# A change to a kernel

A Trainium2 kernel in raw Bass. Each change is traced through the code before it is run; then its result is given, and at the end why.

## The inputs

From the reference program:

~~~python
kernel_name = 'mk_adj_resnorm_d1_adj_r2_5a28fe'
_drawn_inputs = setup_inputs
def setup_inputs(seed: int=0):
    np.random.seed(seed)
    _w = jnp.asarray
    def _rec_inputs():
        import jax
        import jax.numpy as jnp
        _gk = jax.random.key(seed)
        x = 7.22e-05 + 1 * jax.random.normal(jax.random.fold_in(_gk, 1), (128, 128, 512), jnp.float32)
        _a = jax.random.bernoulli(jax.random.fold_in(_gk, 2), 0.125, (128, 128, 128))
        _a = jnp.logical_or(_a, jnp.swapaxes(_a, -1, -2))
        _a = jnp.logical_or(_a, jnp.eye(128, dtype=bool))
        _af = _a.astype(jnp.float32)
        _af = _af * jax.random.uniform(jax.random.fold_in(_gk, 3), (128, 128, 128), jnp.float32, 0.05, 4.42607)
        adj = _af
        return (x, adj)
    x, adj = _rec_inputs()
    def _L0_gnn_setup():
        import jax, jax.numpy as jnp
        import numpy as np
        NUM_HEADS = 16
        key = jax.random.key(seed)
        ks = jax.random.split(key, 7)
        B, N, D = (16, 256, 512)
        return {'x': jax.random.normal(ks[0], (B, N, D), dtype=jnp.float32), 'spatial_encoding': jax.random.normal(ks[1], (B, N, N), dtype=jnp.float32), 'edge_encoding': jax.random.normal(ks[2], (B, N, N), dtype=jnp.float32), 'Wq': jax.random.normal(ks[3], (D, D), dtype=jnp.float32) * D ** (-0.5), 'Wk': jax.random.normal(ks[4], (D, D), dtype=jnp.float32) * D ** (-0.5), 'Wv': jax.random.normal(ks[5], (D, D), dtype=jnp.float32) * D ** (-0.5), 'Wo': jax.random.normal(ks[6], (D, D), dtype=jnp.float32) * D ** (-0.5)}
    _L0_gnn_all = _L0_gnn_setup()
    _L0_gnn_in = {k: v for k, v in _L0_gnn_all.items() if k in ('Wq', 'Wk', 'Wv', 'Wo')}
    del _L0_gnn_all
    return {'x': x, 'adj': adj, 'L0_gnn_Wq': _L0_gnn_in['Wq'], 'L0_gnn_Wk': _L0_gnn_in['Wk'], 'L0_gnn_Wv': _L0_gnn_in['Wv'], 'L0_gnn_Wo': _L0_gnn_in['Wo']}
def setup_inputs(seed=0):
    import zlib
    import numpy as np
    out = dict(_drawn_inputs(seed))
    spreads = {}
    factors = {}
    for name, (base, spread) in spreads.items():
        noise = np.random.default_rng([zlib.crc32(name.encode()), seed]).standard_normal(out[name].shape)
        drawn = base * np.exp(spread * noise) if base else spread * noise
        out[name] = jnp.asarray(drawn.astype(out[name].dtype))
    for name, factor in factors.items():
        out[name] = (out[name] * factor).astype(out[name].dtype)
    return out
~~~

## The kernel

This version passes the check below. Parts that the changes do not touch are left out, as marked.

~~~python
from contextlib import ExitStack
import concourse.bass as bass
from concourse import mybir
F32 = mybir.dt.float32
F32R = mybir.dt.float32r
ALU = mybir.AluOpType
ACT = mybir.ActivationFunctionType
AX = mybir.AxisListType
P = 128
GRAPHS = 128
NODES = 128
D = 512
HEADS = 16
HD = D // HEADS
CH = D // P
TILES = CH
TH = HEADS // TILES
GG = 4
GROUPS = GRAPHS // GG
PHASES = GROUPS * TILES
PAIR = 2
BANKS = 3
BLOCK = 32
BLOCKS = NODES // BLOCK
SCALE = float(D) ** -0.5
# ... lines 26 to 29 left out
WEIGHT = {"q": 0, "k": 1, "v": 2, "o": 3}
# ... lines 31 to 33 left out
        [("k", 0, 1), ("q", 0, 1), ("v", 2, 1), ("o", 2, -1)]]
FIRST_PLAN = [[("q", 1, 0), ("v", 0, 0), ("v", 1, 0), ("v", 2, 0)],
              [("k", 2, 0), ("q", 2, 0), ("v", 3, 0), ("v", 0, 1)],
# ... lines 37 to 49 stand in the diff
    if f < 0:
        plan, g = BEFORE, 0
    elif f == PHASES:
        plan = AFTER
    elif g == GROUPS - 1:
        plan = LAST_PLAN[t]
    else:
        plan = PLAN[t] if g else FIRST_PLAN[t]
    return [(kind, g + ahead, index) for kind, index, ahead in plan if g + ahead >= 0]
def count(kind, g, index):
    return GG * g + index + 1
def bank_uses():
    uses = [use for f in range(-1, PHASES) for use in slots(f)]
    return uses + [use for use in slots(PHASES) if use[2] != 1]
USES = bank_uses()
USE = {use: u for u, use in enumerate(USES)}
def o_slot(g, tile):
    return tile + TILES * (g % PAIR) if tile < TILES - 1 else tile
def window_chunk(f):
    g, t = f // TILES, f % TILES
# ... lines 70 to 78 left out
def build(nc, xt_d, x_d, adj_d, wq_d, wk_d, wv_d, wo_d, out_d, blocks_d):
    ctx = ExitStack()
    with ctx:
# ... lines 82 to 85 left out
        def sem(name):
            return ctx.enter_context(nc.semaphore(name))
        w_hi = sb("w_hi", [P, 4, CH, D], F32R)
        w_lo = sb("w_lo", [P, 4, CH, D], F32R)
        xt_raw = sb("xt_raw", [P, 2, 512])
# ... lines 91 to 94 left out
        v_sb = sb("v_sb", [P, PAIR, GG, D])
        x_sb = sb("x_sb", [P, GG, D])
        adj_sb = sb("adj_sb", [P, PAIR, GG, NODES])
        neg_a = sb("neg_a", [P, GG, TH, NODES])
        e_sb = sb("e_sb", [P, GG, TH, NODES])
        e_b = sb("e_b", [P, GG * TH * NODES])
        e_t = sb("e_t", [P, GG * TH * NODES])
# ... lines 102 to 105 left out
        ident = sb("ident", [P, P])
        constants = sb("constants", [P, 5])
        ones, eps, minus_half, one_and_half, minus_one = (constants[:, c:c + 1] for c in range(5))
        neg_max = sb("neg_max", [P, GG, TH])
        neg_min = sb("neg_min", [P, GG, TH])
        abs_max = sb("abs_max", [P, GG, TH])
        sums = sb("sums", [P, GG, TH])
        recip = sb("recip", [P, GG, TH])
        nonzero = sb("nonzero", [P, GG, TH])
        r_inv = sb("r_inv", [P, GG, TH])
        ln_stats = sb("ln_stats", [P, 2, 6])
        mean_var = sb("mean_var", [P, GG, 2])
        ln_tmp = sb("ln_tmp", [P, 7])
        rstd = sb("rstd", [P, GG])
        shift = sb("shift", [P, GG])
        last_mean_var = sb("last_mean_var", [P, GG, 2])
        two_tmp = sb("two_tmp", [P, 7, 2])
        two_constants = sb("two_constants", [P, 4, 2])
        last_rstd = sb("last_rstd", [P, GG])
        last_shift = sb("last_shift", [P, GG])
# ... lines 126 to 132 stand in the diff
        consts = sem("consts")
        CONSTS = 11
        w_loaded = {(kind, c): sem(f"w{kind}_loaded{c}") for kind in ORDER for c in range(CH)}
        w_hi_done = sem("w_hi_done")
        w_lo_done = sem("w_lo_done")
        wo_lo_done = sem("wo_lo_done")
# ... lines 139 to 144 stand in the diff
        xt_hi_done = sem("xt_hi_done")
        xt0_lo_done = sem("xt0_lo_done")
        xt_lo_done = sem("xt_lo_done")
        made = {kind: sem(f"{kind}_made") for kind in "qkvo"}
# ... lines 149 to 152 left out
        biased = sem("biased")
        min_done = sem("min_done")
        abs_done = sem("abs_done")
        exp_done = sem("exp_done")
        transposed = sem("transposed")
        saved = [sem(f"saved{half}") for half in range(2)]
# ... lines 159 to 164 stand in the diff
        r_done = sem("r_done")
        normalised = sem("normalised")
        o_copied = sem("o_copied")
        values_copied = sem("values_copied")
        last_added = sem("last_added")
        last_lo_done = sem("last_lo_done")
        o_hi_done = sem("o_hi_done")
        o_lo_done = sem("o_lo_done")
        added = sem("added")
        stats_done = sem("stats_done")
        mean_done = sem("mean_done")
        pool_step = sem("pool_step")
# ... lines 177 to 194 stand in the diff
            def stage_w(kind, c):
                sp.dma_start(w_stage[kind][:, c], {"q": wq_d, "v": wv_d, "o": wo_d}[kind][:, c]
                             ).then_inc(w_loaded[kind, c], 16)
            def stage_chunk(g, c):
                sp.dma_start(xt_stage[g, c], xt_d[g, c]).then_inc(xt_staged[g, c], 16)
            def load_chunk(chunk):
# ... lines 201 to 203 left out
                if g > 2 or c >= 2:
                    before = CH * g + c - 2
                    sp.wait_ge(xt_hi_done, before + 1)
                    sp.wait_ge(xt_lo_done, before + 1 - CH)
                sp.dma_start(xt_raw[:, c % 2, :], xt_d[g, c]).then_inc(xt_loaded[c % 2], 16)
            def store(n):
                g, i = n // GG, n % GG
                if n >= 0:
                    sp.wait_ge(normed, n + 1)
# ... lines 213 to 219 stand in the diff
                    sp.wait_ge(wo_lo_done, CH)
# ... lines 221 to 226 stand in the diff
                    rows = slice(BLOCK * a, BLOCK * (a + 1))
                    sp.dma_start(blocks_d[f % 2, a, :, half].rearrange("(b j) c -> j b c", b=BLOCKS),
                                 blocks_half[rows, half]).then_inc(saved[half], 16)
            def move_blocks(f):
                for half in range(2):
                    sp.wait_ge(saved[half], 16 * BLOCKS * (f + 1))
                if f:
                    sp.wait_ge(values_done, f)
                else:
                    sp.wait_ge(xt_lo_done, CH)
                sp.dma_start(e_t[:, :].rearrange("p (a c) -> p a c", a=BLOCKS),
                             blocks_d[f % 2].rearrange("a p m c -> p a (m c)")).then_inc(moved, 16)
# ... lines 239 to 244 left out
            sp.dma_start(adj_sb[:, 0], adj_d[0]).then_inc(adj_loaded[0], 16)
            for c in range(CH):
                stage_chunk(1, c)
            for c in range(CH):
                stage_w("o", c)
            for f in range(PHASES):
# ... lines 251 to 256 stand in the diff
                if t == 0 and g + 1 < GROUPS:
# ... lines 258 to 275 stand in the diff
            pool.memset(ones, 1.0).then_inc(consts, 1)
            pool.memset(eps, EPS).then_inc(consts, 1)
            pool.memset(minus_half, -0.5).then_inc(consts, 1)
# ... lines 279 to 283 left out
            pool.affine_select(out=ident[:, :], in_=ident[:, :], compare_op=ALU.not_equal, fill=1.0,
# ... lines 285 to 288 left out
            def chunk_lo(chunk):
                if chunk:
                    g, c = chunk
                    pool.wait_ge(xt_hi_done, CH * g + c + 1)
                    rest(xt_lo[:, g % PAIR, c, :], xt_raw[:, c % 2, :], xt_hi[:, g % PAIR, c, :]).then_inc(xt_lo_done, 1)
            def add(f, s):
                todo = slots(f)
# ... lines 296 to 314 stand in the diff
                if n > 1:
                    pool.wait_ge(rstd_done, n - 1)
                pool.wait_ge(mean_done, n)
                pool.tensor_tensor(ve, mean_var[:, i, 1:2], eps, ALU.add).then_inc(pool_step, 1)
                pool.tensor_tensor(minus_mean, mean_var[:, i, 0:1], minus_one, ALU.mult).then_inc(pool_step, 1)
                own(1)
                pool.tensor_tensor(y, ve, minus_half, ALU.pow).then_inc(pool_step, 1)
                own(3)
                pool.tensor_tensor(vy, ve, y, ALU.mult).then_inc(pool_step, 1)
                own(4)
                pool.tensor_tensor(vyy, vy, y, ALU.mult).then_inc(pool_step, 1)
                own(5)
                pool.tensor_tensor(half, vyy, minus_half, ALU.mult).then_inc(pool_step, 1)
                own(6)
                pool.tensor_tensor(left, half, one_and_half, ALU.add).then_inc(pool_step, 1)
                own(7)
                pool.tensor_tensor(rstd[:, i:i + 1], y, left, ALU.mult).then_inc(pool_step, 1)
                own(8)
                pool.tensor_tensor(shift[:, i:i + 1], minus_mean, rstd[:, i:i + 1], ALU.mult).then_inc(rstd_done, 1)
            def ln_two(g, half, call):
# ... lines 335 to 343 left out
                pool.wait_ge(rstd_done, n)
                pool.wait_ge(mean_done, n + 2)
                pool.tensor_tensor(ve, moments[:, :, 1], eps, ALU.add).then_inc(pool_step, 1)
                pool.tensor_tensor(minus_mean, moments[:, :, 0], minus_one, ALU.mult).then_inc(pool_step, 1)
# ... lines 348 to 350 left out
                pool.tensor_tensor(vy, ve, y, ALU.mult).then_inc(pool_step, 1)
                own(4)
                pool.tensor_tensor(vyy, vy, y, ALU.mult).then_inc(pool_step, 1)
                own(5)
                pool.tensor_tensor(half_vyy, vyy, minus_half, ALU.mult).then_inc(pool_step, 1)
                own(6)
                pool.tensor_tensor(left, half_vyy, one_and_half, ALU.add).then_inc(pool_step, 1)
                own(7)
                pool.tensor_tensor(to_rstd[:, two], y, left, ALU.mult).then_inc(pool_step, 1)
                own(8)
                pool.tensor_tensor(to_shift[:, two], minus_mean, to_rstd[:, two], ALU.mult).then_inc(rstd_done, 2)
            for c in range(CH):
                pool.wait_ge(xt_hi_done, CH + c + 1)
                rest(xt_lo[:, 1, c, :], xt_stage[1, c], xt_hi[:, 1, c, :]).then_inc(xt_lo_done, 1)
# ... lines 365 to 367 left out
            for f in range(PHASES):
                if f:
                    add(f - 1, -1)
# ... lines 371 to 379 stand in the diff
        @block.tensor
        def _(pe):
            def split_product(out, chunks, lhs_hi, lhs_lo, rhs_hi, rhs_lo, before=None, early=None):
# ... lines 383 to 398 left out
            def wait_bank(u):
                if u >= BANKS:
                    kind, g, index = USES[u - BANKS]
                    free = {"k": k_copied, "q": q_copied, "v": v_copied, "o": o_copied}[kind]
                    n = count(kind, g, index)
                    if kind == "o" and n > LATE_O:
                        free, n = last_added, n - LATE_O
                    pe.wait_ge(free, n)
            def weight_product(kind, g, index, before=None, early=None):
# ... lines 408 to 411 left out
                w, cols = WEIGHT[kind], slice(index * P, (index + 1) * P)
                if kind in "qk":
                    last = split_product(out, CH, lambda c: w_hi[:, w, c, cols], lambda c: w_lo[:, w, c, cols],
                                         lambda c: xt_hi[:, par, c, :], lambda c: xt_lo[:, par, c, :], before, early)
                elif kind == "v":
                    last = split_product(out, CH, lambda c: xt_hi[:, par, c, cols], lambda c: xt_lo[:, par, c, cols],
                                         lambda c: w_hi[:, w, c, :], lambda c: w_lo[:, w, c, :], before)
                else:
                    last = split_product(out, CH, lambda c: o_hi[:, o_slot(g, c), cols],
                                         lambda c: o_lo[:, o_slot(g, c), cols],
                                         lambda c: w_hi[:, w, c, :], lambda c: w_lo[:, w, c, :], before)
                last.then_inc(made[kind], 1)
            def first_product(kind, index):
                def early(c):
                    pe.wait_ge(xt_hi_done, c + 1)
                    pe.wait_ge(w_hi_done, c + 1)
                def before(c):
                    if kind == "k":
                        pe.wait_ge(xt0_lo_done, c + 1)
                    n = CH * ORDER.index(kind) + c + 1
                    pe.wait_ge(w_hi_done, n)
                    pe.wait_ge(w_lo_done, n)
# ... lines 434 to 441 stand in the diff
                last.then_inc(turned, 1)
            def scores(f):
                pe.wait_ge(k_copied, f + 1)
                pe.wait_ge(q_copied, f + 1)
                if f:
                    pe.wait_ge(biased, GG * f)
                slot = f % TILES % 2
                for i in range(GG):
                    nodes = slice(i * NODES, (i + 1) * NODES)
                    for h in range(TH):
                        rows = slice(HD * h, HD * (h + 1))
                        last = pe.matmul(ps_s[h][:, nodes], q_sb[rows, slot, nodes], k_sb[rows, slot, nodes],
                                         start=True, stop=True)
                last.then_inc(scores_done, 1)
            def values(f, quads, out):
# ... lines 457 to 471 stand in the diff
                        last = pe.matmul(out[HD * h:HD * (h + 1), i * P:(i + 1) * P],
                                         v_sb[:, g % PAIR, i, cols], weights, start=True, stop=True)
                last.then_inc(values_done, 1)
            def output(g, index):
                if index == 0:
                    if g == 0:
                        pe.wait_ge(w_hi_done, 4 * CH)
                        pe.wait_ge(wo_lo_done, CH)
                    pe.wait_ge(o_lo_done, TILES * (g + 1))
                weight_product("o", g, index)
            def last_output(index, tiles):
                g = GROUPS - 1
                w, cols, out = WEIGHT["o"], slice(index * P, (index + 1) * P), product_bank("o", g, index)[:, :]
                for c in tiles:
                    hi, lo = o_hi[:, o_slot(g, c), cols], o_lo[:, o_slot(g, c), cols]
                    pe.matmul(out, lo, w_hi[:, w, c, :], start=(c == 0), stop=False)
# ... lines 488 to 493 stand in the diff
            for kind, _, index in slots(-1):
                first_product(kind, index)
            for f in range(LAST):
                scores(f)
                if f > 1:
                    values(f - 2, range(GG), ps_o)
                for kind, g, index in slots(f):
                    if g == 0 and kind == "v":
                        first_product(kind, index)
                        continue
                    if kind == "v" and index == 0:
                        pe.wait_ge(xt_hi_done, CH * (g + 1))
                        pe.wait_ge(xt_lo_done, CH * g)
                    if kind == "o":
                        output(g, index)
                    else:
# ... lines 510 to 542 stand in the diff
        @block.scalar
        def _(act):
            def copy(out, in_, scale=1.0):
                return act.activation(out, in_, ACT.Copy, scale=scale)
            def take(f, s):
                todo = slots(f)
                if not -len(todo) <= s < len(todo):
                    return
                kind, g, index = todo[s]
                if kind == "o" and count(kind, g, index) > LATE_O:
                    return
                in_ = ps_w[USE[kind, g, index] % BANKS][:, :]
                act.wait_ge(made[kind], count(kind, g, index))
                if kind == "o":
                    if g or index:
                        act.wait_ge(added, count(kind, g, index) - 1)
                    copy(y_sb[:, :], in_).then_inc(o_copied, 1)
                elif kind == "v":
                    copy(v_sb[:, g % PAIR, index, :], in_).then_inc(v_copied, 1)
                elif kind == "q":
                    copy(q_sb[:, index % 2, :], in_, SCALE).then_inc(q_copied, 1)
                else:
                    copy(k_sb[:, index % 2, :], in_).then_inc(k_copied, 1)
# ... lines 566 to 569 left out
            def staged_hi(g, c):
                act.wait_ge(xt_staged[g, c], 16)
                copy(xt_hi[:, g, c, :], xt_stage[g, c]).then_inc(xt_hi_done, 1)
            def chunk_hi(chunk):
                if chunk:
                    g, c = chunk
                    if c == 0:
# ... lines 577 to 597 stand in the diff
                    act.wait_ge(transposed, 2 * (f - 1) + i // 2 + 1)
                act.wait_ge(biased, count("t", f, i))
                for h in range(TH):
                    last = act.activation(e_sb[:, i, h, :], neg_a[:, i, h, :], ACT.Exp, scale=-1.0,
# ... lines 602 to 608 stand in the diff
                g, t = f // TILES, f % TILES
                if t == TILES - 1 and g:
                    act.wait_ge(made["o"], GG * g)
                elif g > 1:
                    act.wait_ge(made["o"], GG * (g - 1))
                act.wait_ge(values_done, f + 1)
                copy(o_hi[:, o_slot(g, t), :], ps_o[:, :]).then_inc(o_hi_done, 1)
                if f < LAST - 1:
                    if f:
                        act.wait_ge(o_lo_done, f)
                    act.wait_ge(o_hi_done, f + 1)
                    copy(o_sb[:, :], ps_o[:, :]).then_inc(values_copied, 1)
            def values_hi_half(half):
                cols = slice(2 * P * half, 2 * P * (half + 1))
                bank = last_values_bank(half)
                act.wait_ge(made["o"], GG * (GROUPS - 1))
                act.wait_ge(values_done, PHASES + half)
                copy(o_hi[:, o_slot(GROUPS - 1, TILES - 1), cols], bank[:, cols]).then_inc(o_hi_done, 1)
# ... lines 627 to 639 left out
            for f in range(PHASES):
                if f and slots(f - 1)[-1][0] == "o":
                    take(f - 1, -1)
# ... lines 643 to 648 stand in the diff
                        take(f, i // 2)
                    elif i == 0 and f > 1:
                        values_hi(f - 2)
# ... lines 652 to 673 stand in the diff
            def rest(out, whole, hi):
                return dve.tensor_tensor(out, whole, hi.bitcast(F32), ALU.subtract)
            def weight_lo(kind, c):
                dve.wait_ge(w_hi_done, CH * ORDER.index(kind) + c + 1)
                w = WEIGHT[kind]
                rest(w_lo[:, w, c, :], w_stage[kind][:, c], w_hi[:, w, c, :]).then_inc(w_lo_done, 1)
            def double_adj(g):
                dve.wait_ge(adj_loaded[g % PAIR], 16 * (g // PAIR + 1))
                adj = adj_sb[:, g % PAIR].rearrange("p a b -> p (a b)")
                dve.tensor_scalar(adj, adj, 2.0, None, ALU.mult).then_inc(adj_done, 1)
            def values_lo(f):
                slot = o_slot(f // TILES, f % TILES)
                dve.wait_ge(o_hi_done, f + 1)
                rest(o_lo[:, slot, :], ps_o[:, :], o_hi[:, slot, :]).then_inc(last_lo_done, 1)
            def values_lo_half(half):
                cols = slice(2 * P * half, 2 * P * (half + 1))
                bank = last_values_bank(half)
# ... lines 691 to 729 stand in the diff
                dve.wait_ge(adj_done, g + 1)
                if f:
                    dve.wait_ge(exp_done, GG * f)
                    dve.wait_ge(abs_done, f)
                for i in range(GG):
                    for h in range(TH):
                        last = dve.tensor_tensor_reduce(
                            out=neg_a[:, i, h, :], in0=ps_s[h][:, i * NODES:(i + 1) * NODES],
                            in1=adj_sb[:, g % PAIR, i, :], scale=-1.0, scalar=INF, op0=ALU.add, op1=ALU.min,
                            accum_out=neg_max[:, i, h:h + 1])
                    last.then_inc(biased, 1)
            def smallest(f):
                dve.wait_ge(biased, GG * (f + 1))
                dve.tensor_reduce(neg_min[:, :].rearrange("p a b -> p (a b)"),
                                  neg_a[:, :].rearrange("p a b c -> p (a b) c"), AX.X, ALU.max).then_inc(min_done, 1)
            def largest(f):
# ... lines 746 to 748 left out
                dve.scalar_tensor_tensor(out=abs_max[:, :], in0=neg_max[:, :], scalar=-1.0, in1=neg_min[:, :],
                                         op0=ALU.mult, op1=ALU.max).then_inc(abs_done, 1)
# ... lines 751 to 762 left out
            def row_factors(f, half):
# ... lines 764 to 769 left out
                dve.scalar_tensor_tensor(out=r_inv[:, two], in0=recip[:, two], scalar=0.0, in1=nonzero[:, two],
                                         op0=ALU.max, op1=ALU.mult).then_inc(r_done, 1)
            def normalise(f, half):
                two = slice(2 * half, 2 * half + 2)
                dve.wait_ge(r_done, 2 * f + half + 1)
                dve.scalar_tensor_tensor(out=e_sb[:, two].rearrange("p i h n -> p (i h) n"),
                                         in0=e_sb[:, two].rearrange("p i h n -> p (i h) n"), scalar=BIG,
                                         in1=r_inv[:, two].rearrange("p i h -> p (i h)").unsqueeze(2
                                         ).to_broadcast([P, 2 * TH, NODES]),
                                         op0=ALU.min, op1=ALU.mult).then_inc(normalised, 1)
            def turn_blocks(f, half):
                if f:
                    dve.wait_ge(saved[half], 16 * BLOCKS * f)
                dve.wait_ge(normalised, 2 * f + half + 1)
                dve.transpose(blocks[:, half],
                              e_sb[:, 2 * half:2 * half + 2].rearrange("p i h (b j) -> p (i h) b j", b=BLOCKS)
                              ).then_inc(transposed, 1)
            for c in range(CH):
                dve.wait_ge(xt_hi_done, c + 1)
# ... lines 789 to 796 left out
            for f in range(PHASES):
                bias(f)
# ... lines 799 to 836 stand in the diff
    from concourse.bass_utils import run_bass_kernel_spmd
    x, adj = np.asarray(x), np.asarray(adj)
    def turned(w):
        return np.ascontiguousarray(np.asarray(w).T.reshape(CH, P, D).transpose(1, 0, 2))
    xg = x.reshape(GROUPS, GG, NODES, D)
    arrays = {
        "xt": np.ascontiguousarray(xg.reshape(GROUPS, GG * NODES, CH, P).transpose(0, 2, 3, 1)),
        "x": np.ascontiguousarray(xg.transpose(0, 2, 1, 3)),
        "adj": np.ascontiguousarray(adj.reshape(GROUPS, GG, NODES, NODES).transpose(0, 2, 1, 3)),
        "wq": turned(L0_gnn_Wq),
        "wk": turned(L0_gnn_Wk),
        "wv": turned(L0_gnn_Wv),
        "wo": turned(L0_gnn_Wo),
# ... lines 850 to 852 left out
    out = nc.dram_tensor("out", [GROUPS, NODES, GG, D], F32, kind="ExternalOutput").ap()
    blocks = nc.dram_tensor("blocks", [2, BLOCKS, P, 2, 2 * TH * BLOCK], F32, kind="Internal").ap()
# ... lines 855 to 858 left out
~~~

## The check

Each version is built for the chip and then run in the instruction-level simulator with its race detector on. The run must end, and the outputs must be finite and agree with the reference within bounds. A version can fail by a data race, a semaphore race, a deadlock, NaN or inf, wrong values, a read of memory that it has not written, or a refusal by the build. The simulator fills memory that was never written with NaN and refuses most reads of bytes that still belong to an earlier tile.

## Change 1, to the kernel above

~~~diff
--- before.py
+++ after.py
@@ -37,13 +37,14 @@
               [("k", 3, 0), ("q", 3, 0), ("v", 1, 1)],
               [("k", 0, 1), ("q", 0, 1), ("v", 2, 1)]]
 LAST_PLAN = [PLAN[0],
-             [("k", 2, 0), ("q", 2, 0), ("o", 0, -1)],
-             [("k", 3, 0), ("q", 3, 0), ("o", 1, -1)],
-             [("o", 2, -1), ("o", 3, -1)]]
+             [("k", 2, 0), ("q", 2, 0), ("o", 0, -1), ("o", 1, -1)],
+             [("k", 3, 0), ("q", 3, 0), ("o", 2, -1), ("o", 3, -1)],
+             []]
 BEFORE = [("k", 0, 0), ("q", 0, 0), ("k", 1, 0)]
 O_LAG = GG + 1
 LAST = PHASES - 1
-LATE_O = GRAPHS - GG - 2
+LATE_O = GRAPHS - GG
+AHEAD_O = GRAPHS - 2 * GG + 1
 AFTER = [("o", 0, -1), ("o", 1, -1), ("o", 2, -1), ("o", 3, -1)]
 def slots(f):
     g, t = f // TILES, f % TILES
@@ -126,7 +127,7 @@
         blocks = e_b[:, :].rearrange("p (m b r j) -> p m r b j", m=2, b=BLOCKS, r=2 * TH)
         blocks_half = e_b[:, :].rearrange("p (m b c) -> p m b c", m=2, b=BLOCKS)
         t_blocks = e_t[:, :].rearrange("p (a m i h j) -> p a m i h j", a=BLOCKS, m=2, i=2, h=TH)
-        t_plain = e_t[:, :].rearrange("p (i h n) -> p i h n", i=GG, h=TH)
+        t_plain = e_b[:, :].rearrange("p (i h n) -> p i h n", i=GG, h=TH)
         ps_w = [bank(f"ps_w{n}") for n in range(BANKS)]
         ps_s = [bank(f"ps_s{h}") for h in range(TH)]
         ps_o = bank("ps_o")
@@ -139,6 +140,7 @@
         xt_staged = {(g, c): sem(f"xt_staged{g}{c}") for g in range(PAIR) for c in range(CH)}
         xt_loaded = [sem(f"xt_loaded{n}") for n in range(2)]
         x_loaded = [sem(f"x_loaded{i}") for i in range(GG)]
+        ahead_loaded = sem("ahead_loaded")
         last_x_loaded = sem("last_x_loaded")
         adj_loaded = [sem(f"adj_loaded{n}") for n in range(PAIR)]
         adj_done = sem("adj_done")
@@ -159,6 +161,9 @@
         moved = sem("moved")
         turned = sem("turned")
         turned_copied = sem("turned_copied")
+        last_turned_copied = sem("last_turned_copied")
+        last_normed = sem("last_normed")
+        last_moved = sem("last_moved")
         values_done = sem("values_done")
         nonzero_done = sem("nonzero_done")
         recip_done = sem("recip_done")
@@ -177,18 +182,24 @@
         rstd_done = sem("rstd_done")
         normed = sem("normed")
         stored = [sem(f"stored{i}") for i in range(GG)]
+        last_stored = sem("last_stored")
         w_stage = {"k": v_sb[:, 1], "q": e_sb[:, :].rearrange("p a b c -> p a (b c)"),
                    "v": v_sb[:, 0], "o": x_sb[:, :, :]}
         xt_stage = {(0, c): neg_a[:, c].rearrange("p a b -> p (a b)") for c in range(CH)}
         xt_stage |= {(1, c): e_t[:, 512 * c:512 * (c + 1)] for c in range(CH)}
         def x_row(g, i):
-            return v_sb[:, 1 - g % PAIR, i, :] if g == GROUPS - 1 else x_sb[:, i, :]
+            if g == GROUPS - 1:
+                return v_sb[:, 1 - g % PAIR, i, :]
+            if GG * g + i >= AHEAD_O:
+                return (xt_raw[:, 0, :], xt_raw[:, 1, :],
+                        adj_sb[:, g % PAIR].rearrange("p a b -> p (a b)"))[GG * g + i - AHEAD_O]
+            return x_sb[:, i, :]
         def product_bank(kind, g, index):
             return ps_s[0] if (kind, g, index) == ("o", GROUPS - 1, 1) else ps_w[USE[kind, g, index] % BANKS]
         def turned_bank(i):
-            return ps_s[(1, 2, 3, 1)[i]]
+            return ps_s[1 + i % 2]
         def last_values_bank(half):
-            return ps_s[2] if half else ps_o
+            return ps_o if half else ps_s[3]
         block = ctx.enter_context(nc.Block())
         @block.sync
         def _(sp):
@@ -213,7 +224,7 @@
                     sp.dma_start(out_d[g, :, i, :], x_row(g, i)).then_inc(stored[i], 16)
             def load_x(n):
                 g, i = n // GG, n % GG
-                if n < 0 or g == GROUPS - 1:
+                if n < 0 or n >= AHEAD_O:
                     return
                 if n == 0:
                     sp.wait_ge(w_hi_done, 4 * CH)
@@ -221,6 +232,19 @@
                 if g:
                     sp.wait_ge(stored[i], 16 * g)
                 sp.dma_start(x_sb[:, i, :], x_d[g, :, i, :]).then_inc(x_loaded[i], 16)
+            def load_ahead():
+                g = GROUPS - 2
+                sp.wait_ge(xt_hi_done, CH * GROUPS)
+                sp.wait_ge(xt_lo_done, CH * (GROUPS - 1))
+                sp.wait_ge(biased, GG * TILES * (GROUPS - 1))
+                for n in range(AHEAD_O, LATE_O):
+                    sp.dma_start(x_row(g, n % GG), x_d[g, :, n % GG, :]).then_inc(ahead_loaded, 16)
+            def move_last(half):
+                f = LAST - 1
+                sp.wait_ge(saved[half], 16 * BLOCKS * (f + 1))
+                sp.wait_ge(values_done, f)
+                sp.dma_start(e_t[:, :].rearrange("p (a m c) -> p a m c", a=BLOCKS, m=2)[:, :, half],
+                             blocks_d[f % 2].rearrange("a p m c -> p a m c")[:, :, half]).then_inc(last_moved, 16)
             def save_blocks(f, half):
                 sp.wait_ge(transposed, 2 * f + half + 1)
                 for a in (0, 2, 1, 3):
@@ -251,6 +275,9 @@
                 g, t = f // TILES, f % TILES
                 if f:
                     save_blocks(f - 1, 1)
+                if f == LAST:
+                    move_last(0)
+                    move_last(1)
                 store(f - O_LAG - 3)
                 load_x(f - O_LAG)
                 load_chunk(loaded_chunk(f))
@@ -258,18 +285,26 @@
                     if g:
                         sp.wait_ge(biased, GG * f)
                     sp.dma_start(adj_sb[:, (g + 1) % PAIR], adj_d[g + 1]).then_inc(adj_loaded[(g + 1) % PAIR], 16)
+                if f == LAST:
+                    break
                 if f:
                     move_blocks(f - 1)
+                if f == TILES * (GROUPS - 1):
+                    load_ahead()
                 if f == LAST - 1:
                     sp.wait_ge(values_done, GG * (GROUPS - 1))
                     sp.dma_start(v_sb[:, 1 - (GROUPS - 1) % PAIR], x_d[GROUPS - 1]).then_inc(last_x_loaded, 16)
-                if f < LAST:
-                    save_blocks(f, 0)
-            load_x(PHASES - O_LAG)
-            for n in range(LAST - O_LAG - 2, GRAPHS):
+                save_blocks(f, 0)
+            for n in range(LAST - O_LAG - 2, GRAPHS - 1):
                 store(n)
+            for half in range(2):
+                cols = slice(D // 2 * half, D // 2 * (half + 1))
+                sp.wait_ge(last_normed, half + 1)
+                sp.dma_start(out_d[GROUPS - 1, :, GG - 1, cols], x_row(GROUPS - 1, GG - 1)[:, cols]
+                             ).then_inc(last_stored, 16)
+            sp.wait_ge(last_stored, 32)
             for i in range(GG):
-                sp.wait_ge(stored[i], 16 * GROUPS)
+                sp.wait_ge(stored[i], 16 * (GROUPS - (i == GG - 1)))
         @block.gpsimd
         def _(pool):
             pool.memset(ident[:, :], 0.0).then_inc(consts, 1)
@@ -296,19 +331,20 @@
                 if todo[s][0] == "o":
                     _, g, i = todo[s]
                     row = x_row(g, i)
-                    pool.wait_ge(x_loaded[i], 16 * (g + 1))
+                    if GG * g + i >= AHEAD_O:
+                        pool.wait_ge(ahead_loaded, 16 * (LATE_O - AHEAD_O))
+                    else:
+                        pool.wait_ge(x_loaded[i], 16 * (g + 1))
                     pool.wait_ge(o_copied, count("o", g, i))
                     pool.tensor_tensor(row, y_sb[:, :], row, ALU.add).then_inc(added, 1)
             def values_lo(f):
                 pool.wait_ge(values_copied, f + 1)
                 rest(o_lo[:, o_slot(f // TILES, f % TILES), :], o_sb[:, :], o_hi[:, o_slot(f // TILES, f % TILES), :]
                      ).then_inc(o_lo_done, 1)
-            def ln(f, s):
-                todo = slots(f)
-                if not -len(todo) <= s < len(todo) or todo[s][0] != "o":
+            def ln(f):
+                n, i = f - O_LAG, (f - O_LAG - 1) % GG
+                if n < 1:
                     return
-                _, g, i = todo[s]
-                n = count("o", g, i)
                 ve, minus_mean, y, vy, vyy, half, left = (ln_tmp[:, c:c + 1] for c in range(7))
                 def own(c):
                     pool.wait_ge(pool_step, 8 * (n - 1) + c)
@@ -371,9 +407,10 @@
                 chunk_lo(window_chunk(f))
                 if f > 1:
                     values_lo(f - 2)
-                if f:
-                    ln(f - 1, -1)
+                ln(f)
                 chunk_lo(late_chunk(f))
+                for s in range(len(slots(f)) - 1):
+                    add(f, s)
             ln_two(GROUPS - 2, 1, GG * (GROUPS - 2) + 2)
             ln_two(GROUPS - 1, 0, GG * (GROUPS - 2) + 3)
             ln_two(GROUPS - 1, 1, GG * (GROUPS - 2) + 4)
@@ -434,8 +471,8 @@
                 weight_product(kind, 0, index, before if index == 0 else None, early if kind == "k" else None)
             def turn(i):
                 pe.wait_ge(biased, GG * PHASES)
-                if i == GG - 1:
-                    pe.wait_ge(turned_copied, 1)
+                if i > 1:
+                    pe.wait_ge(turned_copied, i - 1)
                 pe.wait_ge(normalised, 2 * LAST + i // 2 + 1)
                 for h in range(TH):
                     last = pe.transpose(turned_bank(i)[:, h * P:(h + 1) * P], e_sb[:, i, h, :], ident[:, :])
@@ -457,15 +494,19 @@
                 g, t = f // TILES, f % TILES
                 if t == 0:
                     pe.wait_ge(v_copied, GG * (g + 1))
-                if f == LAST:
+                if f == LAST and quads[0]:
                     pe.wait_ge(last_lo_done, 1)
-                elif f:
+                elif f and f < LAST:
                     pe.wait_ge(values_copied, f)
-                if f < LAST:
+                if f < LAST - 1:
                     pe.wait_ge(moved, 16 * (f + 1))
                 for i in quads:
-                    if f == LAST:
-                        pe.wait_ge(turned_copied, i + 1)
+                    if f == LAST - 1:
+                        pe.wait_ge(last_moved, 16 * (i // 2 + 1))
+                    elif f == LAST:
+                        pe.wait_ge(turned_copied, min(i + 1, GG - 1))
+                        if i == GG - 1:
+                            pe.wait_ge(last_turned_copied, 1)
                     for h in range(TH):
                         cols = slice((TH * t + h) * HD, (TH * t + h + 1) * HD)
                         weights = t_plain[:, i, h, :] if f == LAST else t_blocks[:, :, i // 2, i % 2, h, :]
@@ -488,6 +529,9 @@
                     pe.matmul(out, hi, w_lo[:, w, c, :], start=False, stop=False)
                     last = pe.matmul(out, hi, w_hi[:, w, c, :], start=False, stop=(c == TILES - 1))
                 return last
+            def last_input(index):
+                g = GROUPS - 1
+                pe.matmul(product_bank("o", g, index)[:, :], ident[:, :], x_row(g, index), start=False, stop=False)
             pe.wait_ge(consts, CONSTS)
             for n in range(9):
                 pe.matmul(ps_s[0][:, 0:P], ident[:, :], ident[:, :], start=True, stop=True)
@@ -510,33 +554,34 @@
                         weight_product(kind, g, index)
             scores(LAST)
             values(LAST - 2, range(GG), ps_o)
-            for _, g, index in slots(LAST):
-                output(g, index)
-            older, third, late = range(TILES - 2), (TILES - 2,), (TILES - 1,)
+            first, second, third, late = ((c,) for c in range(TILES))
+            pe.wait_ge(o_lo_done, LAST - 2)
+            for index in (0, 2, 3):
+                wait_bank(USE["o", GROUPS - 1, index])
+                last_output(index, first)
+            pe.wait_ge(biased, GG * PHASES)
+            last_output(1, first)
             pe.wait_ge(o_lo_done, LAST - 1)
-            wait_bank(USE["o", GROUPS - 1, 0])
-            last_output(0, older)
-            pe.wait_ge(biased, GG * PHASES)
-            last_output(1, older)
-            wait_bank(USE["o", GROUPS - 1, 2])
-            last_output(2, older)
-            values(LAST - 1, range(GG), ps_o)
+            for index in range(GG):
+                last_output(index, second)
+            pe.wait_ge(last_x_loaded, 16)
+            last_input(2)
+            last_input(3)
             turn(0)
             turn(1)
-            wait_bank(USE["o", GROUPS - 1, 3])
-            last_output(3, older)
+            values(LAST - 1, range(GG), ps_o)
+            values(LAST, (0, 1), last_values_bank(0))
+            turn(2)
+            turn(3)
             pe.wait_ge(last_lo_done, 1)
             last_output(0, third)
             last_output(1, third)
-            values(LAST, (0, 1), last_values_bank(0))
-            turn(2)
-            turn(3)
-            last_output(2, third)
-            last_output(3, third)
+            values(LAST, (2, 3), last_values_bank(1))
             pe.wait_ge(last_lo_done, 2)
             last_output(0, late).then_inc(made["o"], 1)
             last_output(1, late).then_inc(made["o"], 1)
-            values(LAST, (2, 3), last_values_bank(1))
+            last_output(2, third)
+            last_output(3, third)
             pe.wait_ge(last_lo_done, 3)
             last_output(2, late).then_inc(made["o"], 1)
             last_output(3, late).then_inc(made["o"], 1)
@@ -577,21 +622,19 @@
                         act.wait_ge(made["q"], TILES * (g - 1))
                     act.wait_ge(xt_loaded[c % 2], 16 * (2 * (g - 2) + c // 2 + 1))
                     copy(xt_hi[:, g % PAIR, c, :], xt_raw[:, c % 2, :]).then_inc(xt_hi_done, 1)
-            def normalise(f, s):
-                todo = slots(f)
-                if -len(todo) <= s < len(todo) and todo[s][0] == "o":
-                    _, g, i = todo[s]
-                    n = count("o", g, i)
-                    if f == LAST:
-                        n = GG * (GROUPS - 1)
-                    act.wait_ge(rstd_done, n)
-                    row = x_row(g, i)
-                    act.activation(row, row, ACT.Identity, scale=rstd[:, i:i + 1],
-                                   bias=shift[:, i:i + 1]).then_inc(normed, 1)
+            def normalise(n):
+                if n < 0:
+                    return
+                g, i = n // GG, n % GG
+                act.wait_ge(rstd_done, LATE_O if n == LATE_O - 2 else n + 1)
+                row = x_row(g, i)
+                act.activation(row, row, ACT.Identity, scale=rstd[:, i:i + 1],
+                               bias=shift[:, i:i + 1]).then_inc(normed, 1)
             def normalise_last(i):
-                act.wait_ge(rstd_done, GG * (GROUPS - 1) + 2 * (i // 2) + 2)
+                act.wait_ge(rstd_done, LATE_O + 2 * (i // 2) + 2)
                 row = x_row(GROUPS - 1, i)
-                act.activation(row, row, ACT.Identity, scale=last_rstd[:, i:i + 1],
+                in_ = row if i < 2 else product_bank("o", GROUPS - 1, i)[:, :]
+                act.activation(row, in_, ACT.Identity, scale=last_rstd[:, i:i + 1],
                                bias=last_shift[:, i:i + 1]).then_inc(normed, 1)
             def exps(f, i):
                 if f and i % 2 == 0:
@@ -602,7 +645,8 @@
                                           bias=neg_max[:, i, h:h + 1], accum_out=sums[:, i, h:h + 1])
                 last.then_inc(exp_done, 1)
             def turned_out(i):
-                act.wait_ge(values_done, LAST)
+                for half in range(2):
+                    act.wait_ge(saved[half], 16 * BLOCKS * LAST)
                 act.wait_ge(turned, i + 1)
                 copy(t_plain[:, i].rearrange("p a b -> p (a b)"), turned_bank(i)[:, :]).then_inc(turned_copied, 1)
             def values_hi(f):
@@ -643,6 +687,8 @@
                 chunk_hi(window_chunk(f))
                 if f == 0:
                     act.wait_ge(w_lo_done, 2 * CH)
+                if f == LAST:
+                    break
                 for i in range(GG):
                     exps(f, i)
                     if i % 2:
@@ -652,22 +698,25 @@
                 if f == 0:
                     weight_hi("o")
                 else:
-                    normalise(f - 2, -1)
+                    normalise(f - O_LAG - 2)
                 chunk_hi(late_chunk(f))
                 for s in range(2, len(slots(f))):
-                    if slots(f)[s][0] != "o":
+                    if slots(f)[s][0] != "o" or s < len(slots(f)) - 1:
                         take(f, s)
-            normalise(LAST - 1, -1)
-            values_hi(LAST - 1)
+            normalise(LAST - O_LAG - 2)
+            values_hi(LAST - 2)
+            for i in range(GG):
+                exps(LAST, i)
             turned_out(0)
             turned_out(1)
+            values_hi(LAST - 1)
             values_hi_half(0)
             turned_out(2)
-            turned_out(3)
+            normalise(LAST - O_LAG - 1)
             values_hi_half(1)
-            normalise(LAST, 0)
-            normalise(LAST, 1)
-            for i in range(GG):
+            normalise(LATE_O - 2)
+            normalise(LATE_O - 1)
+            for i in range(GG - 1):
                 normalise_last(i)
         @block.vector
         def _(dve):
@@ -691,39 +740,45 @@
                 slot = o_slot(GROUPS - 1, TILES - 1)
                 dve.wait_ge(o_hi_done, PHASES + half)
                 rest(o_lo[:, slot, cols], bank[:, cols], o_hi[:, slot, cols]).then_inc(last_lo_done, 1)
-            def add(f, s):
-                todo = slots(f)
-                if not -len(todo) <= s < len(todo) or todo[s][0] != "o":
+            def turned_out(i):
+                for half in range(2):
+                    dve.wait_ge(saved[half], 16 * BLOCKS * LAST)
+                dve.wait_ge(turned, i + 1)
+                dve.tensor_copy(t_plain[:, i].rearrange("p a b -> p (a b)"), turned_bank(i)[:, :]
+                                ).then_inc(last_turned_copied, 1)
+            def add(i):
+                g = GROUPS - 1
+                row = x_row(g, i)
+                dve.wait_ge(last_x_loaded, 16)
+                dve.wait_ge(made["o"], count("o", g, i))
+                dve.tensor_tensor(row, product_bank("o", g, i)[:, :], row, ALU.add).then_inc(last_added, 1)
+            def stats(n):
+                if n < 0:
                     return
-                kind, g, i = todo[s]
-                n = count(kind, g, i)
+                g, i = n // GG, n % GG
                 row = x_row(g, i)
                 if g < GROUPS - 1:
-                    dve.wait_ge(x_loaded[i], 16 * (g + 1))
-                elif i == 0:
-                    dve.wait_ge(last_x_loaded, 16)
-                dve.wait_ge(made["o"], n)
-                dve.tensor_tensor(row, product_bank(kind, g, i)[:, :], row, ALU.add).then_inc(last_added, 1)
-            def stats(f, s):
-                todo = slots(f)
-                if not -len(todo) <= s < len(todo) or todo[s][0] != "o":
+                    dve.wait_ge(added, n + 1)
+                elif i < 2:
+                    dve.wait_ge(last_added, i + 1)
+                else:
+                    dve.wait_ge(made["o"], n + 1)
+                    row = product_bank("o", g, i)[:, :]
+                if n > 1:
+                    dve.wait_ge(mean_done, n - 1)
+                dve.bn_stats(ln_stats[:, i % 2], row).then_inc(stats_done, 1)
+            def means(n):
+                if n < 0:
                     return
-                kind, g, i = todo[s]
-                n = count(kind, g, i)
-                if n > LATE_O:
-                    dve.wait_ge(last_added, n - LATE_O)
-                else:
-                    dve.wait_ge(added, n)
-                if n > 2:
-                    dve.wait_ge(mean_done, n - 2)
-                dve.bn_stats(ln_stats[:, i % 2], x_row(g, i)).then_inc(stats_done, 1)
-            def means(f, s):
-                todo = slots(f)
-                if not -len(todo) <= s < len(todo) or todo[s][0] != "o":
-                    return
-                kind, g, i = todo[s]
-                dve.wait_ge(stats_done, count(kind, g, i))
+                g, i = n // GG, n % GG
+                dve.wait_ge(stats_done, n + 1)
                 dve.bn_aggr((last_mean_var if g == GROUPS - 1 else mean_var)[:, i, :], ln_stats[:, i % 2]).then_inc(mean_done, 1)
+            def normalise_last(half):
+                i, cols = GG - 1, slice(D // 2 * half, D // 2 * (half + 1))
+                dve.wait_ge(rstd_done, GRAPHS)
+                dve.tensor_scalar(x_row(GROUPS - 1, i)[:, cols], product_bank("o", GROUPS - 1, i)[:, cols],
+                                  last_rstd[:, i:i + 1], last_shift[:, i:i + 1], ALU.mult, ALU.add
+                                  ).then_inc(last_normed, 1)
             def bias(f):
                 g = f // TILES
                 dve.wait_ge(scores_done, f + 1)
@@ -799,38 +854,35 @@
                 smallest(f)
                 reciprocals(f, 0)
                 largest(f)
-                if f:
-                    stats(f - 1, -1)
+                stats(f - O_LAG - 1)
                 any_nonzero(f)
-                if f:
-                    means(f - 1, -1)
+                means(f - O_LAG - 1)
                 row_factors(f, 0)
                 if f % TILES == TILES - 1 and f < LAST:
                     double_adj(f // TILES + 1)
                 normalise(f, 0)
                 if f < LAST:
                     turn_blocks(f, 0)
-                else:
-                    add(LAST, 0)
                 reciprocals(f, 1)
                 row_factors(f, 1)
                 normalise(f, 1)
                 if f < LAST:
                     turn_blocks(f, 1)
-                else:
-                    add(LAST, 1)
+            stats(LATE_O - 2)
+            means(LATE_O - 2)
             values_lo(LAST - 1)
             values_lo_half(0)
-            stats(LAST, 0)
-            means(LAST, 0)
+            turned_out(GG - 1)
+            stats(LATE_O - 1)
+            means(LATE_O - 1)
             values_lo_half(1)
-            stats(LAST, 1)
-            means(LAST, 1)
+            for i in range(GG):
+                if i < 2:
+                    add(i)
+                stats(LATE_O + i)
+                means(LATE_O + i)
             for half in range(2):
-                for i in (2 * half, 2 * half + 1):
-                    add(PHASES, i)
-                    stats(PHASES, i)
-                    means(PHASES, i)
+                normalise_last(half)
 def kernel(x, adj, L0_gnn_Wq, L0_gnn_Wk, L0_gnn_Wv, L0_gnn_Wo):
     import numpy as np
     import concourse.bacc as bacc
~~~

### Trace

1. The diff in order.
 - Plans: `LAST_PLAN` moves o rows into phases 125 and 126 and empties phase 127. `LATE_O` becomes 124 and `AHEAD_O` 121.
 - `t_plain` moves from `e_t` to `e_b`.
 - New semaphores: `ahead_loaded`, `last_turned_copied`, `last_normed`, `last_moved`, `last_stored`.
 - `x_row` puts rows 121 to 123 in `xt_raw` and `adj_sb`. `turned_bank` and `last_values_bank` change PSUM banks.
 - SP: `load_ahead`, `move_last`, and the last row stored in two halves.
 - Pool: `add` waits, `ln(f)` by number, extra `add` calls.
 - PE: waits in `turn` and `values`, `last_input`, a new tail order.
 - Act: `normalise(n)`, `turned_out` waits, a new tail.
 - DVE: `turned_out`, `add`, `stats`, `means`, `normalise_last`, a new tail.

2. Row numbering. Here PHASES is 128, LAST 127, O_LAG 5. Phase 125 produces rows 120 and 121; phase 126 produces 122 and 123. Does every row get taken and added? `range(2, len(slots(f)))` with `s < len(slots(f)) - 1` takes rows 120 and 122 in their own phase, and `take(f - 1, -1)` takes 121 and 123 one phase later. Pool's `for s in range(len(slots(f)) - 1)` adds 120 and 122, and `add(f - 1, -1)` adds the others. At phase 127 the range is `range(-1)`, which is empty. `slots(127)[-1]` is never indexed, since f - 1 is at most 126. The counts agree.

3. Layer norm. `ln(f)` uses n = f - 5, so it runs n = 1 at phase 6 and n = 122 at phase 127. `means(f - O_LAG - 1)` gives row 121 at phase 127, so `mean_done` reaches 122. Then `ln_two(GROUPS - 2, 1, 122)` waits `mean_done` for rows 122 and 123, supplied by `means(LATE_O - 2)` and `means(LATE_O - 1)`. It raises `rstd_done` by 2 to 124, which `normalise(122)` awaits explicitly. The first lines of `ln_two` are left out, but its call numbers still follow 122 single calls of 8 steps. This closes.

4. Rows 121 to 123 in borrowed memory. Can `load_ahead` overwrite live data? It waits `xt_hi_done` 128 and `xt_lo_done` 124; groups 1 to 31 give 31 × 4 = 124 low chunks, so both `xt_raw` halves are dead. It waits `biased` 4 × 4 × 31 = 496, the end of phase 123, the last use of `adj_sb[:, 0]`. Group 31 uses slot 1. Pool waits `ahead_loaded` 48, the full count of three DMAs, so no partial value is consumed. Closed.

5. `t_plain` in `e_b`. The earlier reader is the save DMA. Both copies of `turned_out` wait `saved[half]` 16·4·127, which is every save of phases 0 to 126. DVE writes no blocks in phase 127. Closed by `act.wait_ge(saved[half], 16 * BLOCKS * LAST)` and its DVE twin.

6. Turned banks. `turn(0)` writes `ps_s[1]`, `turn(1)` `ps_s[2]`, `turn(2)` `ps_s[1]` after `turned_copied` 1, and `turn(3)` `ps_s[2]` after 2. `ps_s[3]` holds the first half of the last values, after `biased` 512. The second half goes to `ps_o` after `last_lo_done` 1, which follows both readers of `ps_o`. Closed.

7. `last_input`. The matmul takes `ident` and `v_sb[:, 0, i]` in F32, after `last_x_loaded` 16. It uses `start=False` after `last_output(index, first)` opened the bank with `start=(c == 0)`. The Trainium skill's PSUM page says a matmul without the first flag accumulates where the written bit is set, so x is added. Rows 126 and 127 are then normalised directly from PSUM, after `made["o"]` and `rstd_done`. Closed.

8. The last block move. The old code moved both halves in one DMA on `moved`. Now phase 127 runs `move_last(0)` and `move_last(1)` in succession, each ending `.then_inc(last_moved, 16)`. Before each DMA, SP waits `saved[half]` 64 × 127 = 8128 and `values_done` 126. Does anything make the second wait for the first? `move_last(1)` waits `saved[1]` and the same `values_done`; neither depends on the first DMA's landing. Both can be in flight together.

9. The consumer is `pe.wait_ge(last_moved, 16 * (i // 2 + 1))`: 16 for i = 0 and 1, 32 for i = 2 and 3. At i = 0, PE reads `t_blocks[:, :, 0, 0, h, :]`, the half brought by the first DMA. Could 16 come from other increments? The Trainium skill's DMA page says completion is not FIFO per issuing engine, and that two DMAs in flight on one semaphore can satisfy a wait meant for the first. Eight increments from each DMA reach 16 while half 0 is incomplete. No PE wait ahead of it distinguishes them: `values_copied` 126 precedes the move, and `turn` waits on DVE work only. The intermediate threshold is therefore ambiguous.

10. The other shared semaphores do not have this form. `ahead_loaded` and `last_stored` are awaited only at their totals, 48 and 32. `last_normed` is incremented by two DVE instructions in program order. `stored[3]` expects 16 × 31, matching 31 stores.

11. Deadlock check. `move_last` needs `values_done` 126 from `values(125)`, which needs `moved` 16 × 126 from phase 126. PE's `o_copied` 124 comes from `take(126, -1)`, which needs `added` 123, supplied by Pool in phase 126. Act's `exps(LAST)` follow `values_hi(125)`, whose product PE has already issued. PE's `turn(2)` needs `turned_out(0)`, which needs SP's last save only. DVE's `turned_out(3)` follows `values_lo_half(0)`, which needs values half 0, issued earlier by PE. No cycle appears.

12. Weighing. Rows, borrowed buffers, banks and the tail order close. The wait at 16 on `last_moved` while two unordered DMAs both increment it does not close. It is present in the program regardless of values, and the detector should meet it at `values(LAST - 1)`. The same ambiguity could expose stale `e_t` bytes, but the semaphore is the root. The forecast is a semaphore race.

Verdict before the run: it fails with a semaphore race (chance of passing: 8 in 100).

### Result

The version failed with a semaphore race.

~~~text
SemaphoreRace: PE (I-17448) waits for semaphore $162 last_moved >= 16, which can be met by SP (I-2752) (incremented it to 16) and also by SP (I-2755) (incremented it to 32): on hardware the wait may pass after either.
~~~

## Trying a fix

Step 9 already found it: PE (I-17448) asks `last_moved` for 16, and the `move_last` DMAs, SP (I-2752) at 16 and SP (I-2755) at 32, can each meet that. Each half needs its own semaphore, which keeps the early start of half 0.

~~~diff
--- before.py
+++ after.py
@@ -164,5 +164,5 @@
         last_turned_copied = sem("last_turned_copied")
         last_normed = sem("last_normed")
-        last_moved = sem("last_moved")
+        last_moved = [sem(f"last_moved{half}") for half in range(2)]
         values_done = sem("values_done")
         nonzero_done = sem("nonzero_done")
@@ -245,5 +245,5 @@
                 sp.wait_ge(values_done, f)
                 sp.dma_start(e_t[:, :].rearrange("p (a m c) -> p a m c", a=BLOCKS, m=2)[:, :, half],
-                             blocks_d[f % 2].rearrange("a p m c -> p a m c")[:, :, half]).then_inc(last_moved, 16)
+                             blocks_d[f % 2].rearrange("a p m c -> p a m c")[:, :, half]).then_inc(last_moved[half], 16)
             def save_blocks(f, half):
                 sp.wait_ge(transposed, 2 * f + half + 1)
@@ -503,5 +503,5 @@
                 for i in quads:
                     if f == LAST - 1:
-                        pe.wait_ge(last_moved, 16 * (i // 2 + 1))
+                        pe.wait_ge(last_moved[i // 2], 16)
                     elif f == LAST:
                         pe.wait_ge(turned_copied, min(i + 1, GG - 1))
~~~

Each semaphore now receives one DMA's 16 increments, and PE waits for 16 of the half that it reads, so no other DMA can meet the wait. One semaphore more is used and no order changes, so no deadlock is added. The remaining risk is a fault in the rewritten tail that this race hid; the banks, borrowed rows and counts recounted there agree. Chance of passing: 87 in 100.

The patched version passed the check.

The run confirms that one semaphore per half removes the race and that no second fault lay behind it in the simulator; the patched version was not run on a chip. The patch cures the fault: each wait asks for the full count of the one DMA that writes its half. It adds no order, keeps both moves in flight and the early start of half 0, and costs one semaphore. No other printed place needs the same mending.

## Why change 1 failed

The deciding rule is on the Trainium skill's DMA page: two in-flight DMAs on one semaphore can pass a wait early, which was observed as stale data on trn2. A chip is therefore exposed: PE could read stale `e_t` for graphs 0 and 1 of the group (not run).

Before the change, `move_blocks(f)` for f ≥ 1 waited `values_done` f, which PE posts only after consuming `moved` at 16·f, so its transfers never overlapped.

The trace in hindsight. Steps 8 and 9 decided it, and both hold on the missing order and the ambiguous threshold.

Step 9 is false in "`values_copied` 126 precedes the move". That copy, in `values_hi(125)`, waits `values_done` 126, and so does `move_last`; both follow it and neither is ordered before the other.

Step 11 is false in "needs SP's last save only". Act's `turned_out(0)` also has `act.wait_ge(turned, i + 1)`, that is `turned` ≥ 1 from PE's `turn(0)`. PE issues `turn(0)` earlier, so no cycle follows.

Step 3 rests partly on left-out lines of `ln_two`. The pass of the patched version supports the closings in steps 2 to 7 and 10 to 11 in the simulator only.

To carry over. When a change splits one DMA into two and lets a consumer start after the first, check whether both increment one semaphore while in flight. An intermediate threshold then names neither transfer. Either each in-flight DMA gets its own semaphore, or the second is issued only after the first has landed, or the consumer waits for the total of both.
